# A change to a kernel

A Trainium2 kernel in raw Bass. Each change is traced through the code before it is run; then its result is given, and at the end why.

## The inputs

The reference program's inputs, by name, type and shape:

~~~text
x: float32 [6250, 256]
src: int32 [106250]
dst: int32 [106250]
L0_gnn_W1: float32 [256, 256]
L0_gnn_b1: float32 [256]
L0_gnn_W2: float32 [256, 256]
L0_gnn_b2: float32 [256]
L0_mix_Wq: float32 [256, 256]
L0_mix_Wkv: float32 [512, 256]
L0_mix_Wproj: float32 [256, 256]
L0_mix_bproj: float32 [256]
L0_ffn_router_w: float32 [32, 256]
L0_ffn_router_b: float32 [32]
L0_ffn_W1: float32 [32, 256, 64]
L0_ffn_b1: float32 [32, 64]
L0_ffn_W2: float32 [32, 64, 256]
L0_ffn_b2: float32 [32, 256]
~~~

## The kernel

This version passes the check below. Parts that the changes do not touch are left out, as marked.

~~~python
from contextlib import ExitStack
import concourse.bass as bass
from concourse import mybir
ALU = mybir.AluOpType
ACT = mybir.ActivationFunctionType
F32 = mybir.dt.float32
I32 = mybir.dt.int32
# ... lines 8 to 14 stand in the diff
G = NS // 2
PASS = 5
# ... lines 17 to 22 stand in the diff
    eng.wait_ge(sem, value)
def run(eng, n, stages, peel=4):
    lag = max(l for l, _ in stages)
    half = (n - peel) // 2
    def static(step):
        for l, work in stages:
            if 0 <= step - l < n:
                work(step - l, (step - l) % 2)
    for step in range(peel):
        static(step)
    with eng.Fori(0, half) as i:
        for u in range(2):
            for l, work in stages:
                work(i * 2 + (peel + u - l), (peel + u - l) % 2)
    for step in range(peel + 2 * half, n + lag):
        static(step)
def gps_layer(nc, x, src, dst, wkv, wyz, wq, wproj, bias3, rw, rb, w1, b1, w2, b2, out):
    y_table = nc.dram_tensor("y_table", [N, D], F32).ap()
    with ExitStack() as ctx:
        def sb(name, shape, dt=F32):
            return ctx.enter_context(nc.sbuf_tensor(name, shape, dt))
# ... lines 44 to 163 stand in the diff
            sp.dma_start(w2_sb, w2.rearrange("(j p) d -> p j d", p=128)).then_inc(s_f, 16)
            sp.dma_start(rw_sb[:], rw.rearrange("(c p) o -> p c o", p=128)).then_inc(s_f, 16)
            sp.dma_start(rb_sb[:], rb.rearrange("n -> () n").to_broadcast([128, NE])).then_inc(s_f, 16)
            sp.dma_start(b1_sb[:], b1).then_inc(s_f, 16)
            sp.dma_start(b2_sb[:], b2).then_inc(s_f, 16)
            for k in range(5):
                sp.wait_ge(f_y, 10 * (k + 1))
                for a, b in HALVES:
                    sp.dma_start(o_v[a:b, 10 * k:10 * k + 10], x_sb[a:b, 10 * k:10 * k + 10]).then_inc(f_out, 16)
# ... lines 173 to 197 stand in the diff
                gp.tensor_scalar(ve[:, par:par + 1], mv[:, par, 1:2], EPS, None, ALU.add).then_inc(p_ve, 1)
                gp.wait_ge(p_ve, s + 1)
                gp.tensor_tensor(rs[:, par:par + 1], ve[:, par:par + 1], mhalf[0:NB], ALU.pow).then_inc(v_rs, 1)
                gp.wait_ge(v_xn, s + 1)
# ... lines 202 to 248 stand in the diff
                act.copy(xt[:, par], ps[:, par, 0:250].rearrange("p (c n) -> p c n", c=2)).then_inc(a_xt, 1)
                act.copy(xnT[:, :, bass.ds(s * NB, NB)], ps[:, par, 0:250].rearrange("p (c n) -> p c n", c=2)).then_inc(a_xt2, 1)
            def kv_act(s, par):
                act.wait_ge(pe_kv, s + 1)
# ... lines 253 to 259 left out
                act.activation(kx[:, par], km[:, par], ACT.Exp).then_inc(a_kx, 1)
            run(act, NS, [(0, xt_copy), (1, kv_act)])
            def q_exp(g, par):
                act.wait_ge(v_qm, g + 1)
# ... lines 264 to 269 stand in the diff
                act.wait_ge(f_h, g * JH)
                act.wait_ge(f_lg, g * 2)
                act.copy(xfT[:].rearrange("p c t n -> p (c t n)"), ps[:, 0, 0:500]).then_inc(f_xt, 1)
                act.wait_ge(f_ot, g + 1)
                act.copy(oeT[:].rearrange("p t n -> p (t n)"), ps[0:NE, 1, 0:250]).then_inc(f_os, 1)
                act.wait_ge(f_o, g * 2)
                for j in range(JH):
                    act.wait_ge(f_h, g * JH + j + 1)
                    act.activation(hs[:, j, :], ps[:, 2 + j % 2, 0:250], ACT.Relu, bias=b1_sb[:, j:j + 1]).then_inc(f_hs, 1)
            with act.Fori(0, G) as g:
# ... lines 280 to 286 stand in the diff
                wait(pe, a_xt2, s - 1)
                for c in range(2):
                    mm = pe.transpose(ps[:, par, c * NB:(c + 1) * NB], xn[:, par, c * 128:(c + 1) * 128], ident[0:NB, 0:NB])
                mm.then_inc(pe_tr, 1)
            def kvyz(s, par):
# ... lines 292 to 299 left out
                for c in range(2):
                    mm = pe.matmul(ps[0:NB, 4 + par, :], xt[:, par, c, :], wyz_sb[:, c, :], start=(c == 0), stop=(c == 1))
                mm.then_inc(pe_yz, 1)
            def context(s, par):
                pe.wait_ge(v_kf, s + 1)
                pe.wait_ge(a_v, s + 1)
                for c in range(2):
                    mm = pe.matmul(ps[:, 6 + c, 0:129], kf[:, par, c * 128:(c + 1) * 128], vv[:, par, c * 129:(c + 1) * 129],
                                   start=False, stop=False, skip_group_check=True) if not (isinstance(s, int) and s in (0, NS - 1)) else \
                        pe.matmul(ps[:, 6 + c, 0:129], kf[:, par, c * 128:(c + 1) * 128], vv[:, par, c * 129:(c + 1) * 129],
# ... lines 310 to 316 stand in the diff
            pe.wait_ge(v_ct, 1)
            for c in range(2):
                mm = pe.matmul(ps[:, 1, c * 256:(c + 1) * 256], cbdT[:, c, :], wp_sb[:, c, :], start=True, stop=True)
            mm.then_inc(pe_m, 1)
# ... lines 321 to 337 left out
            def att(g, par):
                pe.wait_ge(v_qs, g + 1)
                wait(pe, v_at, g - 1)
                for t in range(2):
                    for o in range(2):
                        mm = pe.matmul(ps[0:NB, 6 + par, t * 256:(t + 1) * 256],
                                       qs[par][:, o * 250 + t * NB:o * 250 + (t + 1) * NB], msb[:, o, :],
                                       start=(o == 0), stop=(o == 1))
# ... lines 346 to 351 stand in the diff
                    pe.wait_ge(v_oh, it * UN + k + 1)
                    for c in range(PASS):
                        mm = pe.matmul(ps[0:NB, c, 0:D + 1], oneh[:, k % 2, c * NB:(c + 1) * NB], grow[:, k, :],
# ... lines 355 to 368 stand in the diff
                for c in range(2):
                    for t in range(2):
                        mm = pe.transpose(ps[:, 0, c * 250 + t * NB:c * 250 + (t + 1) * NB], fxf[:, t, c * 128:(c + 1) * 128],
                                          ident[0:NB, 0:NB])
                mm.then_inc(f_tr, 1)
                pe.wait_ge(f_xt, g + 1)
                for t in range(2):
                    for c in range(2):
                        mm = pe.matmul(ps[0:NB, 1, t * NE:(t + 1) * NE], xfT[:, c, t, :], rw_sb[:, c, :], start=(c == 0), stop=(c == 1))
# ... lines 378 to 392 left out
                for t in range(2):
                    for j in range(JH):
                        pe.matmul(ps[0:NB, 4 + t, 0:D], hs[:, j, t * NB:(t + 1) * NB], w2_sb[:, j, :], start=(j == 0), stop=False)
                    pe.matmul(ps[0:NB, 4 + t, 0:D], oeT[:, t, :], b2_sb[:], start=False, stop=True).then_inc(f_o, 1)
            with pe.Fori(0, G) as g:
# ... lines 398 to 405 stand in the diff
            v.tensor_tensor(bias[:], biast[:], bias_sb[:, 2], ALU.add).then_inc(v_bias, 1)
            v.wait_ge(s_in, 32)
            def norm(s, par):
                wait(v, v_rs, s - 1)
# ... lines 410 to 418 left out
            def kv_dve(s, par):
# ... lines 420 to 423 left out
                v.wait_ge(p_b, s + 1)
                v.tensor_tensor(x_sb[:, s, :], x_sb[:, s, :], ps[0:NB, 4 + par, 256:512], ALU.add).then_inc(v_base, 1)
                v.wait_ge(a_kx, s + 1)
                wait(v, pe_cx, s - 1)
# ... lines 428 to 440 stand in the diff
            v.tensor_copy(msb[:].rearrange("p c n -> p (c n)"), ps[:, 1, :]).then_inc(v_m, 1)
            def q_min(g, par):
                v.wait_ge(pe_q, g + 1)
                wait(v, a_qx, g - 1)
# ... lines 445 to 448 left out
            def q_scale(g, par):
# ... lines 450 to 454 left out
                wait(v, pe_at, g - 1)
                v.tensor_tensor(qs[par], qf[par], qm2[par], ALU.mult).then_inc(v_qs, 1)
            def base(g, par):
                v.wait_ge(pe_at, g + 1)
# ... lines 459 to 502 stand in the diff
                    v.bn_aggr(fmv[:, t], fst[:, t]).then_inc(f_ag, 1)
                    v.wait_ge(f_ag, s + 1)
                    v.wait_ge(f_rs, s + 1)
# ... lines 506 to 553 left out
~~~

## The check

Each version is built for the chip and then run in the instruction-level simulator with its race detector on. The run must end, and the outputs must be finite and agree with the reference within bounds. A version can fail by a data race, a semaphore race, a deadlock, NaN or inf, wrong values, a read of memory that it has not written, or a refusal by the build. The simulator fills memory that was never written with NaN and refuses most reads of bytes that still belong to an earlier tile.

## Change 1, to the kernel above

~~~diff
--- before.py
+++ after.py
@@ -8,7 +8,15 @@
 U32 = mybir.dt.uint32
 N, D = 6250, 256
 NB, NS = 125, 50
-E, EC = 106250, 832
+E = 106250
+GC = 15
+NG = 56
+GE = 128 * GC
+EC = NG * GC
+NI = NS // 2
+NW = NI * GC
+QP = NG // 2
+RING = 4
 HEADS, DH = 8, 32
 NE, H = 32, 64
 JH = NE * H // 128
@@ -17,6 +25,8 @@
 UN = 8
 EPS = 1e-5
 BIG = 1e30
+BF16 = mybir.dt.bfloat16
+F32R = mybir.dt.float32r
 def wait(eng, sem, value):
     if isinstance(value, int) and value <= 0:
         return
@@ -44,120 +54,170 @@
         def sem(name):
             return ctx.enter_context(nc.semaphore(name))
         ps = ctx.enter_context(nc.psum_tensor("ps", [128, 8, 512], F32))
-        arena = sb("arena", [128, 6000])
-        def part(at, p, *shape):
-            size = 1
-            for k in shape:
-                size *= k
-            names = [f"a{k}" for k in range(len(shape))]
-            flat = arena[0:p, at:at + size]
-            if len(shape) == 1:
-                return flat
-            return flat.rearrange(f"p ({' '.join(names)}) -> p {' '.join(names)}", **{m: k for m, k in zip(names, shape)})
         x_sb = sb("x_sb", [NB, NS, D])
-        agg_sb = sb("agg_sb", [NB, NS, D + 1])
-        xnT = sb("xnT", [128, 2, N])
-        wkv_sb = part(0, 128, 2, 2 * D)
-        wyz_sb = part(1024, 128, 2, 2 * D)
-        wq_sb = sb("wq_sb", [128, 2, D])
-        wp_sb = sb("wp_sb", [128, 2, D])
-        bias_sb = sb("bias_sb", [128, 3, D])
-        bias = sb("bias", [128, D])
-        biast = sb("biast", [128, D])
+        routed = sb("routed", [128, 2, NI, NG])
         ident = sb("ident", [128, 128])
-        st = sb("st", [NB, 2, 6])
-        mv = sb("mv", [NB, 2, 2])
-        rs = sb("rs", [NB, 2])
-        ve = sb("ve", [NB, 2])
         mhalf = sb("mhalf", [128, 1])
-        xn = part(2048, NB, 2, D)
-        xt = part(2560, 128, 2, 2, NB)
-        km = part(3060, NB, 2, D)
-        kx = part(3572, NB, 2, D)
-        kf = part(4084, NB, 2, D)
-        vv = part(4596, NB, 2, D + 2)
-        cx = sb("cx", [128, 2, 129])
-        cbd = sb("cbd", [128, 2, 128])
-        cbdT = sb("cbdT", [128, 2, 128])
-        hmask = sb("hmask", [128, 128])
-        hm0 = sb("hm0", [128, 128])
-        ksb = sb("ksb", [128, 2, 128])
-        msb = sb("msb", [128, 2, D])
-        src_i = sb("src_i", [128, EC], I32)
-        dst_i = sb("dst_i", [128, EC], I32)
-        srcf = src_i[:, :].bitcast(F32)
-        nodes = sb("nodes", [128, PASS, NB])
-        ixb = sb("ixb", [128, 2, UN // 2], U32)
-        grow = part(0, 128, UN, D + 1)
-        oneh = part(2056, 128, 2, PASS * NB)
+        iota_b = sb("iota_b", [128, 256], BF16)
+        window_ix = sb("window_ix", [128, NG], U32)
+        fits = sb("fits", [1, 1], I32)
+        phase = ExitStack()
+        def pb(name, shape, dt=F32):
+            return phase.enter_context(nc.sbuf_tensor(name, shape, dt))[:]
+        src_i = pb("src_i", [128, EC], I32)
+        dst_i = pb("dst_i", [128, EC], I32)
+        sf, df, tf = pb("sf", [128, EC]), pb("df", [128, EC]), pb("tf", [128, EC])
+        bi = pb("bi", [128, EC], I32)
+        bf, tile_f, blk, vs, vd = (pb(n, [128, EC]) for n in ("bf", "tile_f", "blk", "vs", "vd"))
+        valid = pb("valid", [128, EC])
+        base_f = pb("base_f", [128, NG])
+        pcol = pb("pcol", [128, 1])
+        win_f = pb("win_f", [128, NG])
+        iota_i = pb("iota_i", [128, NI])
+        iota_r = pb("iota_r", [128, 128], BF16)
+        restart = pb("restart", [128, NW], BF16)
+        before = pb("before", [128, 128], BF16)
+        ident_b = pb("ident_b", [128, 128], BF16)
+        ones_f = pb("ones_f", [128, 128])
+        ohI = [pb(f"ohI{k}", [128, NW], BF16) for k in range(2)]
+        pre = [pb(f"pre{k}", [128, NW], BF16) for k in range(2)]
+        prod = [pb(f"prod{k}", [128, NW]) for k in range(2)]
+        vals = [pb(f"vals{k}", [128, GC, 2, NI], BF16) for k in range(2)]
+        ohr = [pb(f"ohr{k}", [128, GC, 128], BF16) for k in range(2)]
+        rank = pb("rank", [128, EC])
+        top = pb("top", [128, 4])
+        good = pb("good", [128, 4])
+        phase.close()
+        agg_sb = pb("agg_sb", [NB, NS, D + 1])
+        xnT = pb("xnT", [128, 2, N])
+        wkv_sb = pb("wkv_sb", [128, 2, 2 * D])
+        wyz_sb = pb("wyz_sb", [128, 2, 2 * D])
+        wq_sb = pb("wq_sb", [128, 2, D])
+        wp_sb = pb("wp_sb", [128, 2, D])
+        bias_sb = pb("bias_sb", [128, 3, D])
+        bias = pb("bias", [128, D])
+        biast = pb("biast", [128, D])
+        st = pb("st", [NB, 2, 6])
+        mv = pb("mv", [NB, 2, 2])
+        rs = pb("rs", [NB, 2])
+        ve = pb("ve", [NB, 2])
+        xn = pb("xn", [NB, 2, D])
+        xt = pb("xt", [128, 2, 2, NB])
+        km = pb("km", [NB, 2, D])
+        kx = km
+        kf = pb("kf", [NB, 2, D])
+        vv = pb("vv", [NB, 2, D + 2])
+        cx = pb("cx", [128, 2, 129])
+        cbd = pb("cbd", [128, 2, 128])
+        cbdT = pb("cbdT", [128, 2, 128])
+        hmask = pb("hmask", [128, 128])
+        hm0 = pb("hm0", [128, 128])
+        ksb = pb("ksb", [128, 2, 128])
+        msb = pb("msb", [128, 2, D])
+        qm = [pb(f"qm{k}", [128, 500])[:] for k in range(2)]
+        qx = qm
+        dn = [pb(f"dn{k}", [128, 500])[:] for k in range(2)]
+        qm2 = dn
+        qf = [pb(f"qf{k}", [128, 500])[:] for k in range(2)]
+        qs = [wkv_sb[:, k, 0:500] for k in range(2)]
+        phase.close()
+        y_hi = pb("y_hi", [128, NG, D + 2], F32R)
+        y_lo = pb("y_lo", [128, NG, D], F32R)
+        raw = pb("raw", [128, 4, D])
+        wix = pb("wix", [128, 2, 4], U32)
+        cnt_T = [pb(f"cnt_T{k}", [128, 2, 2, 128], F32R) for k in range(2)]
+        oht = pb("oht", [128, RING, 2, 128], BF16)
+        ohs = pb("ohs", [128, RING, 2, 256], BF16)
+        cm = pb("cm", [NB, 2])
+        cr = pb("cr", [NB, 2])
+        phase.close()
+        agg2 = pb("agg2", [NB, NS, D + 1])
+        src2 = pb("src2", [128, EC], I32)
+        dst2 = pb("dst2", [128, EC], I32)
+        srcf = pb("srcf", [128, EC])
+        nodes = pb("nodes", [128, PASS, NB])
+        ixb = pb("ixb", [128, 2, UN // 2], U32)
+        grow = pb("grow", [128, UN, D + 1])
+        oneh = pb("oneh", [128, 2, PASS * NB])
+        rc = pb("rc", [NB, NS])
+        rc0 = pb("rc0", [NB, NS])
+        phase.close()
+        w1_sb = pb("w1_sb", [128, 2, NE * H])
+        w2_sb = pb("w2_sb", [128, JH, D])
+        hs = pb("hs", [128, JH, 250])
+        off0 = pb("off0", [NE, NE * H])
+        rw_sb = pb("rw_sb", [128, 2, NE])
+        rb_sb = pb("rb_sb", [128, NE])
+        b1_sb = pb("b1_sb", [128, JH])
+        b2_sb = pb("b2_sb", [NE, D])
+        iota_e = pb("iota_e", [128, NE])
+        xfT = pb("xfT", [128, 2, 2, NB])
+        lg = pb("lg", [NB, 2, NE])
+        mx = pb("mx", [NB, 2, 8])
+        mi = pb("mi", [NB, 2, 8], U32)
+        mf = pb("mf", [NB, 2, 1])
+        oe = pb("oe", [NB, 2, NE])
+        oeT = pb("oeT", [NE, 2, NB])
+        fst = pb("fst", [NB, 2, 6])
+        fmv = pb("fmv", [NB, 2, 2])
+        frs = pb("frs", [NB, 2])
+        fve = pb("fve", [NB, 2])
+        fxf = pb("fxf", [NB, 2, D])
+        phase.close()
         s_in, s_w, s_id, s_c = sem("s_in"), sem("s_w"), sem("s_id"), sem("s_c")
         v_bias, v_st, v_ag, v_rs, v_xn = sem("v_bias"), sem("v_st"), sem("v_ag"), sem("v_rs"), sem("v_xn")
         p_b, pe_tr, a_xt, a_xt2, pe_kv, pe_yz = sem("p_b"), sem("pe_tr"), sem("a_xt"), sem("a_xt2"), sem("pe_kv"), sem("pe_yz")
         v_km, a_kx, v_kf, a_v, a_y, v_base, pe_cx = (sem(n) for n in ("v_km", "a_kx", "v_kf", "a_v", "a_y", "v_base", "pe_cx"))
-        y_out, v_cx, v_cm, pe_ct, v_ct, pe_m, v_m = (sem(n) for n in ("y_out", "v_cx", "v_cm", "pe_ct", "v_ct", "pe_m", "v_m"))
+        y_out, v_cx, v_bd, pe_ct, v_ct, pe_m, v_m = (sem(n) for n in ("y_out", "v_cx", "v_bd", "pe_ct", "v_ct", "pe_m", "v_m"))
         pe_q, v_qm, a_qx, v_qf, pe_dn, v_dn, v_rc, v_qs, pe_at, v_at = (sem(n) for n in (
             "pe_q", "v_qm", "a_qx", "v_qf", "pe_dn", "v_dn", "v_rc", "v_qs", "pe_at", "v_at"))
         s_e, v_e, p_ix, p_z, v_sub, v_oh, pe_e, pe_pass, v_agg = (sem(n) for n in (
             "s_e", "v_e", "p_ix", "p_z", "v_sub", "v_oh", "pe_e", "pe_pass", "v_agg"))
         g_in = [sem(f"g_in{k}") for k in range(UN)]
-        s_f, p_ve = sem("s_f"), sem("p_ve")
+        s_f, p_ve, p_k = sem("s_f"), sem("p_ve"), sem("p_k")
         f_c, f_rc, f_x1, f_st, f_ag, f_rs, f_xf = (sem(n) for n in ("f_c", "f_rc", "f_x1", "f_st", "f_ag", "f_rs", "f_xf"))
         f_tr, f_xt, f_lg, f_lb, f_mx, f_ix, f_if, f_oh, f_ot, f_os, f_h, f_hs, f_o, f_r, f_y = (sem(n) for n in (
             "f_tr", "f_xt", "f_lg", "f_lb", "f_mx", "f_ix", "f_if", "f_oh", "f_ot", "f_os", "f_h", "f_hs", "f_o", "f_r", "f_y"))
         f_out = sem("f_out")
         alone_v, alone_gp = sem("alone_v"), sem("alone_gp")
-        xnT_flat = xnT[:, :, :].rearrange("p a b -> p (a b)")
-        w1_sb = xnT_flat[:, 0:2 * NE * H].rearrange("p (c j) -> p c j", c=2)
-        w2_sb = xnT_flat[:, 4096:4096 + JH * D].rearrange("p (j d) -> p j d", j=JH)
-        hs = xnT_flat[:, 8192:8192 + JH * 250].rearrange("p (j n) -> p j n", j=JH)
-        rw_sb = sb("rw_sb", [128, 2, NE])
-        rb_sb = sb("rb_sb", [128, NE])
-        b1_sb = sb("b1_sb", [128, JH])
-        b2_sb = sb("b2_sb", [NE, D])
-        off0 = part(3306, NE, NE * H)
-        iota_e = sb("iota_e", [128, NE])
-        rc = sb("rc", [NB, NS])
-        rc0 = sb("rc0", [NB, NS])
-        xfT = sb("xfT", [128, 2, 2, NB])
-        lg = sb("lg", [NB, 2, NE])
-        mx = sb("mx", [NB, 2, 8])
-        mi = sb("mi", [NB, 2, 8], U32)
-        mf = sb("mf", [NB, 2, 1])
-        oe = sb("oe", [NB, 2, NE])
-        oeT = sb("oeT", [NE, 2, NB])
-        fst = sb("fst", [NB, 2, 6])
-        fmv = sb("fmv", [NB, 2, 2])
-        frs = sb("frs", [NB, 2])
-        fxf = sb("fxf", [NB, 2, D])
-        qm = [part(0 + 500 * k, 128, 500) for k in range(2)]
-        qx = [part(1000 + 500 * k, 128, 500) for k in range(2)]
-        qf = [part(2000 + 500 * k, 128, 500) for k in range(2)]
-        dn = [part(3000 + 500 * k, 128, 500) for k in range(2)]
-        qs = [part(4000 + 500 * k, 128, 500) for k in range(2)]
-        qm2 = [part(5000 + 500 * k, 128, 500) for k in range(2)]
+        r_ld, r_pad, r_v, pe_base, r_fit, pe_fit = (sem(n) for n in ("r_ld", "r_pad", "r_v", "pe_base", "r_fit", "pe_fit"))
+        r_oh, r_pre, pe_rk, r_prod, r_r, r_ohr, p_val, pe_rt, a_rv, r_ready = (sem(n) for n in (
+            "r_oh", "r_pre", "pe_rk", "r_prod", "r_r", "r_ohr", "p_val", "pe_rt", "a_rv", "r_ready"))
+        w_ix, a_hi, v_lo, v_o, pe_a, a_cn, pe_d, v_cm, v_cr, v_ev, x1_ready = (sem(n) for n in (
+            "w_ix", "a_hi", "v_lo", "v_o", "pe_a", "a_cn", "pe_d", "w_cm", "w_cr", "v_ev", "x1_ready"))
+        p_one, b_rc, b_x1, q_c = sem("p_one"), sem("b_rc"), sem("b_x1"), sem("q_c")
+        w_in = [sem(f"w_in{k}") for k in range(4)]
         x_v = x.rearrange("(b s) d -> b s d", s=NS)
         y_v = y_table.rearrange("(b s) d -> b s d", s=NS)
         o_v = out.rearrange("(b s) d -> b s d", s=NS)
         HALVES = ((0, 112), (112, NB))
         block = ctx.enter_context(nc.Block())
+        def load_edges(eng, t_src, t_dst, done):
+            last = E - (NG - 1) * GE
+            rows = last // GC
+            for t, w in ((t_src, src), (t_dst, dst)):
+                eng.dma_start(t[:, 0:(NG - 1) * GC].rearrange("p (g c) -> p g c", c=GC),
+                              w[0:(NG - 1) * GE].rearrange("(g p c) -> p g c", p=128, c=GC)).then_inc(done, 16)
+                eng.dma_start(t[0:rows, (NG - 1) * GC:EC],
+                              w[(NG - 1) * GE:(NG - 1) * GE + rows * GC].rearrange("(p c) -> p c", c=GC)).then_inc(done, 16)
+                eng.dma_start(t[rows:rows + 1, (NG - 1) * GC:(NG - 1) * GC + last - rows * GC],
+                              w[(NG - 1) * GE + rows * GC:E].rearrange("(p c) -> p c", p=1)).then_inc(done, 16)
         @block.sync
         def _(sp):
+            sp.wait_ge(r_pad, 2)
+            load_edges(sp, src_i, dst_i, r_ld)
             for a, b in HALVES:
                 sp.dma_start(x_sb[a:b], x_v[a:b]).then_inc(s_in, 16)
+            sp.wait_ge(r_fit, 1)
+            sp.wait_ge(a_rv, NG)
             for k, (t, w) in enumerate(((wkv_sb, wkv), (wyz_sb, wyz), (wq_sb, wq), (wp_sb, wproj))):
                 sp.dma_start(t[:], w.rearrange("(c p) o -> p c o", p=128)).then_inc(s_w, 16)
             sp.dma_start(bias_sb[:], bias3.rearrange("a d -> () a d").to_broadcast([128, 3, D])).then_inc(s_w, 16)
-            full = E // EC
-            sp.wait_ge(v_e, 2)
-            for t, w in ((src_i, src), (dst_i, dst)):
-                sp.dma_start(t[0:full], w[0:full * EC].rearrange("(p c) -> p c", c=EC)).then_inc(s_e, 16)
-                sp.dma_start(t[full:full + 1, 0:E - full * EC],
-                             w[full * EC:E].rearrange("(p c) -> p c", p=1)).then_inc(s_e, 16)
             for k in range(5):
                 sp.wait_ge(a_y, 10 * (k + 1))
                 for a, b in HALVES:
                     sp.dma_start(y_v[a:b, 10 * k:10 * k + 10], agg_sb[a:b, 10 * k:10 * k + 10, 0:D]).then_inc(y_out, 16)
-            sp.wait_ge(pe_q, G)
+            sp.wait_ge(x1_ready, 1)
             for c in range(2):
                 sp.dma_start(w1_sb[:, c].rearrange("p (e h) -> p e h", e=NE),
                              w1[:, c * 128:(c + 1) * 128].rearrange("e p h -> p e h")).then_inc(s_f, 16)
@@ -173,25 +233,44 @@
             sp.wait_ge(f_out, 160)
         @block.gpsimd
         def _(gp):
-            gp.memset(ident[:], 0.0).then_inc(s_id, 1)
+            gp.memset(src_i[:], -1).then_inc(r_pad, 1)
+            gp.memset(dst_i[:], 0).then_inc(r_pad, 1)
+            gp.memset(ident[:], 0.0).then_inc(q_c, 1)
+            gp.memset(ident_b[:], 0.0).then_inc(q_c, 1)
+            gp.memset(before[:], 1.0).then_inc(q_c, 1)
+            gp.memset(ones_f[:], 1.0).then_inc(q_c, 1)
+            gp.memset(restart[:], 1.0).then_inc(q_c, 1)
+            gp.memset(mhalf[:], -0.5).then_inc(q_c, 1)
+            gp.wait_ge(q_c, 6)
+            for m in (ident, ident_b):
+                gp.affine_select(out=m[:], in_=m[:], compare_op=ALU.not_equal, fill=1.0, base=0,
+                                 pattern=[[-1, 128]], channel_multiplier=1).then_inc(q_c, 1)
+            gp.affine_select(out=before[:], in_=before[:], compare_op=ALU.is_gt, fill=0.0, base=0,
+                             pattern=[[1, 128]], channel_multiplier=-1).then_inc(q_c, 1)
+            gp.memset(restart[:].rearrange("p (i c) -> p i c", c=GC)[:, :, 0:1], 0.0).then_inc(q_c, 1)
+            for t, pattern, base, mult in ((iota_b, [[1, 256]], 1, 0), (iota_r, [[1, 128]], 0, 0),
+                                           (iota_i, [[1, NI]], 0, 0), (pcol, [[1, 1]], 0, 1)):
+                gp.iota(t[:], pattern, base=base, channel_multiplier=mult, allow_small_or_imprecise_dtypes=True).then_inc(q_c, 1)
+            def values(g, par):
+                gp.wait_ge(r_oh, g + 1)
+                wait(gp, pe_rt, g - 1)
+                hot = ohI[par][:].rearrange("p (i c) -> p c i", c=GC)
+                for k, t in enumerate((vd, vs)):
+                    col = t[:, bass.ds(g * GC, GC)].rearrange("p (c a) -> p c a", a=1).to_broadcast([128, GC, NI])
+                    gp.tensor_tensor(vals[par][:, :, k, :], hot, col, ALU.mult).then_inc(p_val, 1)
+            run(gp, NG, [(0, values)])
+            gp.wait_ge(r_fit, 1)
+            gp.wait_ge(a_rv, NG)
             gp.memset(hm0[:], 1.0).then_inc(s_id, 1)
+            gp.memset(vv[:], 1.0).then_inc(s_id, 1)
             gp.wait_ge(s_id, 2)
-            gp.affine_select(out=ident[:], in_=ident[:], compare_op=ALU.not_equal, fill=1.0, base=0,
-                             pattern=[[-1, 128]], channel_multiplier=1).then_inc(s_id, 1)
             gp.affine_select(out=hm0[:].rearrange("p (a b) -> p a b", b=DH), in_=hm0[:].rearrange("p (a b) -> p a b", b=DH),
                              compare_op=ALU.is_ge, fill=0.0, base=0,
                              pattern=[[-DH, 128 // DH], [0, DH]], channel_multiplier=1).then_inc(s_id, 1)
-            gp.wait_ge(s_id, 4)
+            gp.wait_ge(s_id, 3)
             gp.affine_select(out=hmask[:].rearrange("p (a b) -> p a b", b=DH), in_=hm0[:].rearrange("p (a b) -> p a b", b=DH),
                              compare_op=ALU.is_ge, fill=0.0, base=DH - 1,
                              pattern=[[DH, 128 // DH], [0, DH]], channel_multiplier=-1).then_inc(s_id, 1)
-            gp.iota(nodes[:], [[1, PASS], [NS, NB]], base=0, channel_multiplier=0,
-                    allow_small_or_imprecise_dtypes=True).then_inc(s_id, 1)
-            gp.iota(iota_e[:], [[1, NE]], base=0, channel_multiplier=0,
-                    allow_small_or_imprecise_dtypes=True).then_inc(s_id, 1)
-            gp.memset(vv[:], 1.0).then_inc(s_id, 1)
-            gp.memset(mhalf[:], -0.5).then_inc(s_id, 1)
-            gp.wait_ge(s_id, 9)
             def add_bias(s, par):
                 gp.wait_ge(v_ag, s + 1)
                 gp.sem_inc(alone_gp, 1)
@@ -202,47 +281,73 @@
                 gp.tensor_tensor(x_sb[:, s, :], x_sb[:, s, :], bias[0:NB], ALU.add).then_inc(p_b, 1)
             gp.wait_ge(v_bias, 2)
             run(gp, NS, [(0, add_bias)])
-            gp.wait_ge(s_e, 64)
             gp.wait_ge(y_out, 160)
             gp.wait_ge(v_at, G)
-            gp.memset(grow[:], 1.0).then_inc(s_c, 1)
-            gp.memset(off0[:], 0.0).then_inc(s_c, 1)
-            gp.wait_ge(s_c, 2)
+            fast = gp.value_load(fits[0:1, 0:1], min_val=0, max_val=1)
+            with gp.If(fast == 1):
+                gp.memset(y_hi[:, :, D:D + 2], 1.0).then_inc(p_one, 1)
+                with gp.Fori(0, NG // 4) as j:
+                    gp.tensor_copy(wix[:, 0, :], window_ix[:, bass.ds(j * 4, 4)]).then_inc(w_ix, 1)
+                    gp.wait_ge(w_ix, j + 1)
+                    for k in range(4):
+                        gp.wait_ge(v_lo, j * 4)
+                        gp.sem_inc(alone_gp, 1)
+                        gp.indirect_dma_start(raw[:, k, :], None, y_table,
+                                              bass.IndirectOffsetOnAxis(ap=wix[:, 0, k:k + 1], axis=0)).then_inc(w_in[k], 16)
+            with gp.If(fast == 0):
+                gp.memset(src2[:], -1).then_inc(s_c, 1)
+                gp.memset(dst2[:], 0).then_inc(s_c, 1)
+                gp.memset(grow[:], 1.0).then_inc(s_c, 1)
+                gp.iota(nodes[:], [[1, PASS], [NS, NB]], base=0, channel_multiplier=0,
+                        allow_small_or_imprecise_dtypes=True).then_inc(s_c, 1)
+                gp.wait_ge(s_c, 4)
+                load_edges(gp, src2, dst2, s_e)
+                gp.wait_ge(s_e, 96)
+                def gather(it, j, first):
+                    for hf in range(2):
+                        if not first:
+                            for k in range(UN // 2):
+                                gp.wait_ge(g_in[hf * UN // 2 + k], it * 16)
+                        gp.tensor_copy(ixb[:, hf, :], dst2[:, bass.ds(j * UN + hf * (UN // 2), UN // 2)]).then_inc(p_ix, 1)
+                        gp.wait_ge(p_ix, it * 2 + hf + 1)
+                        for k in range(UN // 2):
+                            kk = hf * (UN // 2) + k
+                            if not first:
+                                gp.wait_ge(pe_e, it * UN - (UN - kk - 1))
+                            gp.sem_inc(alone_gp, 1)
+                            gp.indirect_dma_start(grow[:, kk, 0:D], None, y_table,
+                                                  bass.IndirectOffsetOnAxis(ap=ixb[:, hf, k:k + 1], axis=0)
+                                                  ).then_inc(g_in[kk], 16)
+                STEPS = EC // UN
+                gather(0, 0, True)
+                with gp.Fori(1, STEPS) as j:
+                    gather(j, j, False)
+                with gp.Fori(1, NS // PASS) as r:
+                    with gp.Fori(0, STEPS) as j:
+                        gather(r * STEPS + j, j, False)
+            gp.wait_ge(x1_ready, 1)
+            gp.memset(off0[:], 0.0).then_inc(p_k, 1)
+            gp.iota(iota_e[:], [[1, NE]], base=0, channel_multiplier=0, allow_small_or_imprecise_dtypes=True).then_inc(p_k, 1)
+            gp.wait_ge(p_k, 2)
             gp.affine_select(out=off0[:].rearrange("p (a b) -> p a b", b=H), in_=off0[:].rearrange("p (a b) -> p a b", b=H),
                              compare_op=ALU.is_equal, fill=-BIG, base=0,
-                             pattern=[[-1, NE], [0, H]], channel_multiplier=1).then_inc(s_c, 1)
-            def gather(it, j, first):
-                for hf in range(2):
-                    if not first:
-                        for k in range(UN // 2):
-                            gp.wait_ge(g_in[hf * UN // 2 + k], it * 16)
-                    gp.tensor_copy(ixb[:, hf, :], dst_i[:, bass.ds(j * UN + hf * (UN // 2), UN // 2)]).then_inc(p_ix, 1)
-                    gp.wait_ge(p_ix, it * 2 + hf + 1)
-                    for k in range(UN // 2):
-                        kk = hf * (UN // 2) + k
-                        if not first:
-                            gp.wait_ge(pe_e, it * UN - (UN - kk - 1))
-                        gp.sem_inc(alone_gp, 1)
-                        gp.indirect_dma_start(grow[:, kk, 0:D], None, y_table,
-                                              bass.IndirectOffsetOnAxis(ap=ixb[:, hf, k:k + 1], axis=0)
-                                              ).then_inc(g_in[kk], 16)
-            STEPS = EC // UN
-            gather(0, 0, True)
-            with gp.Fori(1, STEPS) as j:
-                gather(j, j, False)
-            with gp.Fori(1, NS // PASS) as r:
-                with gp.Fori(0, STEPS) as j:
-                    gather(r * STEPS + j, j, False)
+                             pattern=[[-1, NE], [0, H]], channel_multiplier=1).then_inc(p_k, 1)
             with gp.Fori(0, G) as g:
                 for t in range(2):
                     gp.wait_ge(f_ag, g * 2 + t + 1)
                     gp.sem_inc(alone_gp, 1)
-                    gp.tensor_scalar(ve[:, t:t + 1], fmv[:, t, 1:2], EPS, None, ALU.add).then_inc(p_ve, 1)
+                    gp.tensor_scalar(fve[:, t:t + 1], fmv[:, t, 1:2], EPS, None, ALU.add).then_inc(p_ve, 1)
                     gp.wait_ge(p_ve, g * 2 + t + 1 + NS)
-                    gp.tensor_tensor(frs[:, t:t + 1], ve[:, t:t + 1], mhalf[0:NB], ALU.pow).then_inc(f_rs, 1)
+                    gp.tensor_tensor(frs[:, t:t + 1], fve[:, t:t + 1], mhalf[0:NB], ALU.pow).then_inc(f_rs, 1)
         @block.scalar
         def _(act):
-            act.wait_ge(s_id, 8)
+            def store_slots(g, par):
+                act.wait_ge(pe_rt, g + 1)
+                act.copy(routed[:, :, :, bass.ds(g, 1)].rearrange("p k i a -> p k (i a)"),
+                         ps[:, 2 + par, 0:2 * NI].rearrange("p (k i) -> p k i", k=2)).then_inc(a_rv, 1)
+            run(act, NG, [(0, store_slots)])
+            act.wait_ge(r_fit, 1)
+            act.wait_ge(s_id, 4)
             def xt_copy(s, par):
                 act.wait_ge(pe_tr, s + 1)
                 wait(act, pe_yz, s - 1)
@@ -264,6 +369,27 @@
                 wait(act, v_qf, g - 1)
                 act.activation(qx[par], qm[par], ACT.Exp).then_inc(a_qx, 1)
             run(act, G, [(0, q_exp)])
+            def high(q):
+                for t in range(2):
+                    k = (2 * q + t) % 4 if isinstance(q, int) else t
+                    act.wait_ge(w_in[k], 16 * ((2 * q + t) // 4 + 1))
+                    act.copy(y_hi[:, 2 * q + t, 0:D], raw[:, k, :]).then_inc(a_hi, 1)
+            def counts(n, par):
+                act.wait_ge(pe_a, n + 1)
+                wait(act, pe_d, n - 1)
+                act.copy(cnt_T[par][:].rearrange("p t h n -> p (t h n)"), ps[:, par, :]).then_inc(a_cn, 1)
+            act.wait_ge(v_at, G)
+            fast = act.value_load(fits[0:1, 0:1], min_val=0, max_val=1)
+            with act.If(fast == 1):
+                for q in range(QP):
+                    high(q)
+                    if q >= 2:
+                        counts(q - 2, q % 2)
+                for q in range(QP - 2, QP):
+                    counts(q, q % 2)
+                with act.Fori(QP // 4, NI * QP // 4) as m:
+                    for u in range(4):
+                        counts(m * 4 + u, u % 2)
             act.wait_ge(s_f, 112)
             def xf_copy(g, par):
                 act.wait_ge(f_tr, g + 1)
@@ -280,7 +406,30 @@
                 xf_copy(g, 0)
         @block.tensor
         def _(pe):
-            pe.wait_ge(s_id, 8)
+            pe.wait_ge(q_c, 14)
+            pe.wait_ge(r_v, 1)
+            pe.matmul(ps[:, 4, 0:NG], ones_f[0:1, :], df[0:1, :].rearrange("p (g c) -> p g c", c=GC)[:, :, 0:1].rearrange("p g a -> p (g a)"),
+                      start=True, stop=True).then_inc(pe_base, 1)
+            def ranks(g, par):
+                pe.wait_ge(r_pre, g + 1)
+                wait(pe, r_prod, g - 1)
+                total = pre[par][:].rearrange("p (i c) -> p i c", c=GC)[:, :, GC - 1:GC].to_broadcast([128, NI, GC])
+                pe.matmul(ps[:, par, 0:NW], before[:], total, start=True, stop=False)
+                pe.matmul(ps[:, par, 0:NW], ident_b[:], pre[par][:], start=False, stop=True).then_inc(pe_rk, 1)
+            def route(g, par):
+                pe.wait_ge(r_ohr, g + 1)
+                pe.wait_ge(p_val, g * 2 + 2)
+                wait(pe, a_rv, g - 1)
+                for c in range(GC):
+                    mm = pe.matmul(ps[:, 2 + par, 0:2 * NI], ohr[par][:, c, :], vals[par][:, c].rearrange("p k i -> p (k i)"),
+                                   start=(c == 0), stop=(c == GC - 1))
+                mm.then_inc(pe_rt, 1)
+            run(pe, NG, [(0, ranks), (1, route)])
+            pe.wait_ge(r_ready, 1)
+            pe.matmul(ps[0:1, 5, 0:1], good[:, 3:4], ones_f[:, 0:1], start=True, stop=True).then_inc(pe_fit, 1)
+            pe.wait_ge(r_fit, 1)
+            pe.wait_ge(a_rv, NG)
+            pe.wait_ge(s_id, 4)
             pe.wait_ge(s_w, 80)
             def tr(s, par):
                 pe.wait_ge(v_xn, s + 1)
@@ -310,7 +459,7 @@
                                   start=(s == 0), stop=(s == NS - 1), skip_group_check=True)
                 mm.then_inc(pe_cx, 1)
             run(pe, NS, [(0, tr), (1, kvyz), (2, context)])
-            pe.wait_ge(v_cm, 4)
+            pe.wait_ge(v_bd, 4)
             for c in range(2):
                 mm = pe.transpose(ps[:, 0, c * 128:(c + 1) * 128], cbd[:, c, :], ident[:])
             mm.then_inc(pe_ct, 1)
@@ -346,6 +495,47 @@
                 mm.then_inc(pe_at, 1)
             run(pe, G, [(0, q), (1, den), (2, att)])
             pe.wait_ge(v_at, G)
+            def count(n, buf, par):
+                pe.wait_ge(v_o, n + 1)
+                wait(pe, a_cn, n - 1)
+                for t in range(2):
+                    mm = pe.matmul(ps[:, par, t * 256:(t + 1) * 256], oht[:, buf, t, :], ohs[:, buf, t, :], start=True, stop=True)
+                mm.then_inc(pe_a, 1)
+            def add_up(n, q, par, first, last):
+                pe.wait_ge(a_cn, n + 1)
+                for t in range(2):
+                    g = q * 2 + t
+                    for h in range(2):
+                        w = cnt_T[par][:, t, h, 0:NB + 1]
+                        pe.matmul(ps[0:NB + 1, 2 + h, 0:D + 2], w, y_hi[:, g, :], start=(first and t == 0), stop=False)
+                        mm = pe.matmul(ps[0:NB + 1, 2 + h, 0:D], w, y_lo[:, g, :], start=False, stop=(last and t == 1))
+                mm.then_inc(pe_d, 1)
+            def block_sums(i, n0, windows):
+                def ready(q):
+                    if windows:
+                        pe.wait_ge(v_lo, q * 2 + 2)
+                        if q == 0:
+                            pe.wait_ge(p_one, 1)
+                for q in range(4):
+                    count(n0 + q, q, q % 2)
+                    if q:
+                        if q == 1 and not windows:
+                            pe.wait_ge(v_ev, i)
+                        ready(q - 1)
+                        add_up(n0 + (q - 1), q - 1, (q - 1) % 2, q == 1, False)
+                with pe.Fori(1, QP // 4) as m:
+                    for u in range(4):
+                        count(n0 + m * 4 + u, u, u % 2)
+                        if windows:
+                            pe.wait_ge(v_lo, m * 8 + u * 2)
+                        add_up(n0 + m * 4 + (u - 1), m * 4 + (u - 1), (u - 1) % 2, False, False)
+                ready(QP - 1)
+                add_up(n0 + (QP - 1), QP - 1, (QP - 1) % 2, False, True)
+            fast = pe.value_load(fits[0:1, 0:1], min_val=0, max_val=1)
+            with pe.If(fast == 1):
+                block_sums(0, 0, True)
+                with pe.Fori(1, NI) as i:
+                    block_sums(i, i * QP, False)
             def edges(it, first, last):
                 for k in range(UN):
                     pe.wait_ge(g_in[k], it * 16 + 16)
@@ -355,14 +545,16 @@
                                        start=(first and k == 0), stop=(last and k == UN - 1), skip_group_check=True)
                     mm.then_inc(pe_e, 1)
             STEPS = EC // UN
-            with pe.Fori(0, NS // PASS) as r:
-                pe.wait_ge(v_agg, r)
-                edges(r * STEPS, True, False)
-                with pe.Fori(1, STEPS - 1) as j:
-                    edges(r * STEPS + j, False, False)
-                edges(r * STEPS + (STEPS - 1), False, True)
-            pe.wait_ge(v_agg, NS // PASS)
-            pe.wait_ge(s_c, 3)
+            with pe.If(fast == 0):
+                pe.wait_ge(s_c, 4)
+                with pe.Fori(0, NS // PASS) as r:
+                    pe.wait_ge(v_agg, r)
+                    edges(r * STEPS, True, False)
+                    with pe.Fori(1, STEPS - 1) as j:
+                        edges(r * STEPS + j, False, False)
+                    edges(r * STEPS + (STEPS - 1), False, True)
+            pe.wait_ge(x1_ready, 1)
+            pe.wait_ge(p_k, 3)
             pe.wait_ge(s_f, 112)
             def ffn(g):
                 pe.wait_ge(f_xf, g * 2 + 2)
@@ -398,8 +590,70 @@
                 ffn(g)
         @block.vector
         def _(v):
-            v.memset(src_i[:], -1).then_inc(v_e, 1)
-            v.memset(dst_i[:], 0).then_inc(v_e, 1)
+            steps = [0]
+            def then(ins):
+                steps[0] += 1
+                ins.then_inc(r_v, 1)
+                v.wait_ge(r_v, steps[0])
+            v.wait_ge(r_ld, 96)
+            then(v.tensor_copy(df[:], dst_i[:]))
+            then(v.tensor_copy(sf[:], src_i[:]))
+            then(v.tensor_scalar(tf[:], sf[:], -(NS - 1) / 2, 1.0 / NS, ALU.add, ALU.mult))
+            then(v.tensor_copy(bi[:], tf[:]))
+            then(v.tensor_copy(bf[:], bi[:]))
+            then(v.scalar_tensor_tensor(tile_f[:], bf[:], -float(NS), sf[:], ALU.mult, ALU.add))
+            then(v.tensor_scalar(tf[:], tile_f[:], 0.5, -0.25, ALU.mult, ALU.add))
+            then(v.tensor_copy(bi[:], tf[:]))
+            then(v.tensor_copy(blk[:], bi[:]))
+            then(v.scalar_tensor_tensor(tf[:], blk[:], -2.0, tile_f[:], ALU.mult, ALU.add))
+            then(v.scalar_tensor_tensor(tf[:], tf[:], 128.0, bf[:], ALU.mult, ALU.add))
+            then(v.tensor_scalar(vs[:], tf[:], 1.0, None, ALU.add))
+            then(v.tensor_scalar(valid[:], sf[:], 0.0, None, ALU.is_ge))
+            then(v.tensor_scalar(tf[:], valid[:], -1000.0, 1000.0, ALU.mult, ALU.add))
+            then(v.tensor_tensor(blk[:], blk[:], tf[:], ALU.add))
+            v.wait_ge(pe_base, 1)
+            then(v.tensor_copy(base_f[:], ps[:, 4, 0:NG]))
+            then(v.tensor_tensor(tf[:].rearrange("p (g c) -> p g c", c=GC), df[:].rearrange("p (g c) -> p g c", c=GC),
+                                 base_f[:].rearrange("p (g a) -> p g a", a=1).to_broadcast([128, NG, GC]), ALU.subtract))
+            then(v.tensor_scalar(vd[:], tf[:], 1.0, None, ALU.add))
+            then(v.tensor_tensor(tf[:], tf[:], valid[:], ALU.mult))
+            then(v.tensor_reduce(top[:, 0:1], tf[:], mybir.AxisListType.X, ALU.max))
+            then(v.tensor_reduce(top[:, 1:2], tf[:], mybir.AxisListType.X, ALU.min))
+            then(v.tensor_scalar(win_f[:], base_f[:], pcol[:, 0:1], float(N - 1), ALU.add, ALU.min))
+            then(v.tensor_copy(window_ix[:], win_f[:]))
+            v.wait_ge(q_c, 14)
+            def hot_block(g, par):
+                wait(v, p_val, 2 * (g - 1))
+                col = blk[:, bass.ds(g * GC, GC)].rearrange("p (a c) -> p a c", a=1).to_broadcast([128, NI, GC])
+                v.tensor_tensor(ohI[par][:].rearrange("p (i c) -> p i c", c=GC), col,
+                                iota_i[:].rearrange("p (i a) -> p i a", a=1).to_broadcast([128, NI, GC]), ALU.is_equal).then_inc(r_oh, 1)
+                v.wait_ge(r_oh, g + 1)
+                wait(v, pe_rk, g - 1)
+                v.sem_inc(alone_v, 1)
+                v.tensor_tensor_scan(pre[par][:], restart[:], ohI[par][:], 0.0, ALU.mult, ALU.add).then_inc(r_pre, 1)
+            def hot_rank(g, par):
+                v.wait_ge(pe_rk, g + 1)
+                v.scalar_tensor_tensor(prod[par][:], ps[:, par, 0:NW], -1.0, ohI[par][:], ALU.add, ALU.mult).then_inc(r_prod, 1)
+                v.wait_ge(r_prod, g + 1)
+                wait(v, pe_rt, g - 1)
+                v.tensor_reduce(rank[:, bass.ds(g * GC, GC)], prod[par][:].rearrange("p (i c) -> p c i", c=GC),
+                                mybir.AxisListType.X, ALU.add).then_inc(r_r, 1)
+                v.wait_ge(r_r, g + 1)
+                for c in range(GC):
+                    last = v.tensor_scalar(ohr[par][:, c, :], iota_r[:], rank[:, bass.ds(g * GC + c, 1)], None, ALU.is_equal)
+                last.then_inc(r_ohr, 1)
+            run(v, NG, [(0, hot_block), (1, hot_rank)])
+            v.wait_ge(r_r, NG)
+            then(v.tensor_reduce(top[:, 2:3], rank[:], mybir.AxisListType.X, ALU.max))
+            then(v.tensor_scalar(good[:, 0:1], top[:, 0:1], 127.0, None, ALU.is_le))
+            then(v.tensor_scalar(good[:, 1:2], top[:, 1:2], 0.0, None, ALU.is_ge))
+            then(v.tensor_scalar(good[:, 2:3], top[:, 2:3], 127.0, None, ALU.is_le))
+            then(v.tensor_tensor(good[:, 0:1], good[:, 0:1], good[:, 1:2], ALU.mult))
+            v.tensor_tensor(good[:, 3:4], good[:, 0:1], good[:, 2:3], ALU.mult).then_inc(r_ready, 1)
+            v.wait_ge(pe_fit, 1)
+            v.tensor_scalar(fits[:], ps[0:1, 5, 0:1], 128.0, None, ALU.is_equal).then_inc(r_fit, 1)
+            v.wait_ge(r_fit, 1)
+            v.wait_ge(a_rv, NG)
             v.wait_ge(s_w, 80)
             v.tensor_tensor(biast[:], bias_sb[:, 0], bias_sb[:, 1], ALU.add).then_inc(v_bias, 1)
             v.wait_ge(v_bias, 1)
@@ -428,13 +682,13 @@
                 v.scalar_tensor_tensor(kf[:, par], ps[0:NB, 2 + par, 0:256], 0.0, kx[:, par], ALU.max, ALU.add).then_inc(v_kf, 1)
             run(v, NS, [(0, norm), (1, kv_dve)])
             v.wait_ge(pe_cx, NS)
-            v.wait_ge(s_id, 8)
+            v.wait_ge(s_id, 4)
             for c in range(2):
                 v.tensor_copy(cx[:, c], ps[:, 6 + c, 0:129]).then_inc(v_cx, 1)
             v.wait_ge(v_cx, 2)
             for c in range(2):
-                v.tensor_tensor(cbd[:, c], cx[:, c, 0:128], hmask[:], ALU.mult).then_inc(v_cm, 1)
-                v.tensor_scalar(ksb[:, c], hmask[:], cx[:, c, 128:129], None, ALU.mult).then_inc(v_cm, 1)
+                v.tensor_tensor(cbd[:, c], cx[:, c, 0:128], hmask[:], ALU.mult).then_inc(v_bd, 1)
+                v.tensor_scalar(ksb[:, c], hmask[:], cx[:, c, 128:129], None, ALU.mult).then_inc(v_bd, 1)
             v.wait_ge(pe_ct, 1)
             v.tensor_copy(cbdT[:].rearrange("p c n -> p (c n)"), ps[:, 0, 0:256]).then_inc(v_ct, 1)
             v.wait_ge(pe_m, 1)
@@ -459,44 +713,80 @@
                 v.tensor_tensor(x_sb[:, bass.ds(g * 2, 2), :], x_sb[:, bass.ds(g * 2, 2), :],
                                 ps[0:NB, 6 + par, :].rearrange("p (t d) -> p t d", t=2), ALU.add).then_inc(v_at, 1)
             run(v, G, [(0, q_min), (1, q_scale), (2, base)])
-            v.wait_ge(s_e, 64)
-            v.tensor_copy(srcf[:], src_i[:]).then_inc(v_sub, 1)
             v.wait_ge(v_at, G)
-            v.wait_ge(v_sub, 1)
-            v.wait_ge(y_out, 160)
-            STEPS = EC // UN
-            def hot(it, j, first):
-                for k in range(UN):
-                    if not (first and k < 2):
+            def low(q):
+                for t in range(2):
+                    v.wait_ge(a_hi, 2 * q + t + 1)
+                    v.tensor_tensor(y_lo[:, 2 * q + t, :], raw[:, (2 * q + t) % 4, :], y_hi[:, 2 * q + t, 0:D].bitcast(F32),
+                                    ALU.subtract).then_inc(v_lo, 1)
+            def hot_slots(n, q, buf, i):
+                wait(v, pe_a, n - (RING - 1))
+                for t in range(2):
+                    c = i * NG + q * 2 + t
+                    v.tensor_scalar(oht[:, buf, t, :], iota_b[:, 0:128], routed[:, 0].rearrange("p i g -> p (i g)")[:, bass.ds(c, 1)],
+                                    None, ALU.is_equal)
+                    last = v.tensor_scalar(ohs[:, buf, t, :], iota_b[:], routed[:, 1].rearrange("p i g -> p (i g)")[:, bass.ds(c, 1)],
+                                           None, ALU.is_equal)
+                last.then_inc(v_o, 1)
+            def means(i):
+                v.wait_ge(pe_d, i * QP + QP)
+                v.tensor_scalar(cm[:], ps[0:NB, 2:4, D], 1.0, None, ALU.max).then_inc(v_cm, 1)
+                v.wait_ge(v_cm, i + 1)
+                v.reciprocal(cr[:], cm[:]).then_inc(v_cr, 1)
+                v.wait_ge(v_cr, i + 1)
+                for h in range(2):
+                    last = v.scalar_tensor_tensor(x_sb[:, i * 2 + h, :], ps[0:NB, 2 + h, 0:D], cr[:, h:h + 1], x_sb[:, i * 2 + h, :],
+                                                  ALU.mult, ALU.add)
+                last.then_inc(v_ev, 1)
+            fast = v.value_load(fits[0:1, 0:1], min_val=0, max_val=1)
+            with v.If(fast == 1):
+                for q in range(QP):
+                    hot_slots(q, q, q % RING, 0)
+                    low(q)
+                with v.Fori(1, NI) as i:
+                    for q in range(RING):
+                        hot_slots(i * QP + q, q, q, i)
+                    means(i - 1)
+                    with v.Fori(1, QP // RING) as m:
+                        for u in range(RING):
+                            hot_slots(i * QP + m * RING + u, m * RING + u, u, i)
+                means(NI - 1)
+                v.wait_ge(v_ev, NI)
+            with v.If(fast == 0):
+                v.wait_ge(s_c, 4)
+                v.wait_ge(s_e, 96)
+                v.tensor_copy(srcf[:], src2[:]).then_inc(v_sub, 1)
+                STEPS = EC // UN
+                def hot(it, j):
+                    for k in range(UN):
                         v.wait_ge(pe_e, it * UN + k - 1)
-                    v.tensor_scalar(oneh[:, k % 2], nodes[:].rearrange("p a b -> p (a b)"),
-                                    srcf[:, bass.ds(j * UN + k, 1)], None, ALU.is_equal).then_inc(v_oh, 1)
-            with v.Fori(0, NS // PASS) as r:
-                v.wait_ge(v_sub, r + 1)
-                for k in range(2):
-                    v.wait_ge(pe_e, r * STEPS * UN)
-                    v.tensor_scalar(oneh[:, k], nodes[:].rearrange("p a b -> p (a b)"), srcf[:, k:k + 1], None, ALU.is_equal).then_inc(v_oh, 1)
-                for k in range(2, UN):
-                    v.wait_ge(pe_e, r * STEPS * UN + (k - 1))
-                    v.tensor_scalar(oneh[:, k % 2], nodes[:].rearrange("p a b -> p (a b)"), srcf[:, k:k + 1], None, ALU.is_equal).then_inc(v_oh, 1)
-                with v.Fori(1, STEPS) as j:
-                    hot(r * STEPS + j, j, False)
-                v.wait_ge(pe_e, r * STEPS * UN + STEPS * UN)
-                v.tensor_copy(agg_sb[:, bass.ds(r * PASS, PASS), :], ps[0:NB, 0:PASS, 0:D + 1]).then_inc(v_agg, 1)
-                v.wait_ge(v_oh, r * STEPS * UN + STEPS * UN)
-                v.tensor_scalar(srcf[:], srcf[:], -float(PASS), None, ALU.add).then_inc(v_sub, 1)
-            v.wait_ge(v_agg, NS // PASS)
-            v.tensor_scalar(rc0[:], agg_sb[:, :, D], 1.0, None, ALU.max).then_inc(f_rc, 1)
-            v.wait_ge(f_rc, 1)
-            v.reciprocal(rc[:], rc0[:]).then_inc(f_rc, 1)
-            v.wait_ge(f_rc, 2)
+                        v.tensor_scalar(oneh[:, k % 2], nodes[:].rearrange("p a b -> p (a b)"),
+                                        srcf[:, bass.ds(j * UN + k, 1)], None, ALU.is_equal).then_inc(v_oh, 1)
+                with v.Fori(0, NS // PASS) as r:
+                    v.wait_ge(v_sub, r + 1)
+                    for k in range(UN):
+                        v.wait_ge(pe_e, r * STEPS * UN + (k - 1 if k >= 2 else 0))
+                        v.tensor_scalar(oneh[:, k % 2], nodes[:].rearrange("p a b -> p (a b)"), srcf[:, k:k + 1], None, ALU.is_equal).then_inc(v_oh, 1)
+                    with v.Fori(1, STEPS) as j:
+                        hot(r * STEPS + j, j)
+                    v.wait_ge(pe_e, r * STEPS * UN + STEPS * UN)
+                    v.tensor_copy(agg2[:, bass.ds(r * PASS, PASS), :], ps[0:NB, 0:PASS, 0:D + 1]).then_inc(v_agg, 1)
+                    v.wait_ge(v_oh, r * STEPS * UN + STEPS * UN)
+                    v.tensor_scalar(srcf[:], srcf[:], -float(PASS), None, ALU.add).then_inc(v_sub, 1)
+                v.wait_ge(v_agg, NS // PASS)
+                v.tensor_scalar(rc0[:], agg2[:, :, D], 1.0, None, ALU.max).then_inc(b_rc, 1)
+                v.wait_ge(b_rc, 1)
+                v.reciprocal(rc[:], rc0[:]).then_inc(b_rc, 1)
+                v.wait_ge(b_rc, 2)
+                with v.Fori(0, NS) as t:
+                    v.scalar_tensor_tensor(x_sb[:, t, :], agg2[:, t, 0:D], rc[:, bass.ds(t, 1)], x_sb[:, t, :], ALU.mult, ALU.add).then_inc(b_x1, 1)
+                v.wait_ge(b_x1, NS)
+            v.sem_inc(x1_ready, 1)
             v.wait_ge(s_f, 112)
+            v.wait_ge(p_k, 3)
             with v.Fori(0, G) as g:
                 for t in range(2):
                     s = g * 2 + t
-                    v.scalar_tensor_tensor(x_sb[:, s, :], agg_sb[:, s, 0:D], rc[:, bass.ds(s, 1)], x_sb[:, s, :], ALU.mult, ALU.add).then_inc(f_x1, 1)
-                    v.wait_ge(f_x1, s + 1)
-                    v.sem_inc(alone_v, 1)
                     v.bn_stats(fst[:, t], x_sb[:, s, :]).then_inc(f_st, 1)
                     v.wait_ge(f_st, s + 1)
                     v.sem_inc(alone_v, 1)
~~~

### Trace

1. Hunks in order.
 - Constants: E=106250, GC=15, NG=56, GE=1920, EC=840, NI=25, NW=375, QP=28, RING=4, plus BF16 and F32R.
 - Allocation: `arena` goes. `pb` tensors on `phase` are freed and reallocated as five overlapping sets (routing, attention, fast sums, slow sums, FFN). `kx=km`, `qx=qm`, `qm2=dn`, `qs` in `wkv_sb`. New semaphores.
 - sync: edges load after `r_pad`, weights after `r_fit` and `a_rv`, FFN weights after `x1_ready`.
 - gpsimd: constants on `q_c`, `values`, window gathers through `wix` and `raw`, and a slow branch.
 - scalar: `store_slots`, `high`, `counts`.
 - tensor: `ranks`, `route`, `count`, `add_up`; banks 0 to 5.
 - vector: edge arithmetic, `hot_block`, `hot_rank`, fit test, `low`, `hot_slots`, `means`, slow branch.

2. Does the space fit? Permanent bytes per partition: 51200 + 11200 + 512 + 4 + 512 + 224 + 4 = 63656. Attention set: agg_sb 51400, xnT 50000, wkv and wyz 8192, wq and wp 4096, biases 5120, st/mv/rs/ve 80, xn/xt/km/kf/vv 10208, cx to msb 7176, qm/dn/qf 12000, sum 148272. Total 211928 against about 208 KiB. The margin is about 900 bytes; rounding each tensor to 32 bytes costs a few hundred. Fast sums: y_hi 57792, y_lo 57344, raw 4096, wix 32, cnt_T 4096, oht 2048, ohs 4096, about 129.5 KB, smaller. It fits.

3. Constants. `q_c` counts 6 memsets, 2 + 1 selects, 1 memset and 4 iotas = 14, which matches `wait_ge(q_c, 14)`. The vector engine reads `pcol` before its own `q_c` wait. Is that unordered? It first passes `v.wait_ge(pe_base, 1)`, and the PE issued that matmul after `pe.wait_ge(q_c, 14)`. Ordered. Edges: 55*1920=105600, leaving 650, 43 full rows and 5 more. Six DMAs give `r_ld` 96, and both fills precede them by `r_pad` 2.

4. Routing pipeline. At g=2, `hot_block` rewrites ohI[0] after `p_val` >= 2, so both `values` of g=0 are done; pre[0] after `pe_rk` >= 1. PE bank 0 at g=2 waits `r_prod` >= 1; bank 2 waits `a_rv` >= 1. ohr[0] and vals[0] wait `pe_rt` >= 1. The same offsets hold at g=30 and g=55. `before[k,m]`=1 for m>k, so rank is the exclusive partition prefix plus the inclusive run minus one. bf16 values: vd reaches 128, vs reaches 253, both exact below 256. Empty slots hold 0, which `iota_b`, starting at 1, never matches.

5. Handover to attention. Every engine waits `r_fit` 1 and `a_rv` 56. These follow the last route matmul, the last gpsimd product and the fit matmul, so the old set is idle. `s_id` reaches 2+1+1 = 4 as waited. `km` in place: km[par] of s is rewritten after kv_dve(s-1) waited `pe_cx` >= s-2, which implies the kf read of s-2 is complete. `qs` in wkv_sb is written after `pe_cx` NS, past all wkv reads. Several middle lines here are left out and are not judged.

6. Handover to the fast sums. `y_hi` covers agg_sb, still read by the y stores. gpsimd waits `y_out` 160 and `v_at` 25; scalar writes y_hi only after `w_in`, which follows. Vector writes oht and ohs after `v_at`, over xt, km, kf and vv, all consumed by then. Closed.

7. Counts by number. `hot_slots(4)` refills buffer 0 after `pe_a` >= 1; n=31 waits 28. `count(2)` waits `a_cn` 1. `counts(2)` waits `pe_d` 1. `add_up` of q=m*4+u-1 needs v_lo 2q+2 = 8m+2u, as written. Scalar covers n=0..27, then Fori(7,175) covers 28..699 = 25*28. `means(0)` waits `pe_d` 28 and the PE waits `v_ev` 1 before restarting banks 2 and 3. Could startup stall? high(2) needs windows 4 and 5, hence v_lo 4, which low(0) and low(1) give with no wait on counts. No cycle.

8. Gather loop, by hand. j=0: `gp.tensor_copy(wix[:, 0, :], window_ix[:, bass.ds(j * 4, 4)]).then_inc(w_ix, 1)`, wait `w_ix` 1, `v_lo` >= 0 four times, four indirect DMAs whose offsets are `wix[:, 0, k:k + 1]`, incrementing w_in[0..3]. j=1: the first instruction is again the copy into `wix[:, 0, :]`. What orders it after the offset reads of the four DMAs of j=0? `wait_ge(w_ix, 1)` covers only the copy. `wait_ge(v_lo, 4)`, which would imply all four gathers landed, stands after this copy, inside the k loop. At the copy of j=1 the last v_lo threshold passed is 0; at j=7 it is 24, covering DMAs of j<=5 only, while those of j=6 are open. No `w_in` wait stands on gpsimd at all.

9. Does the second plane of `wix` help? It is [128, 2, 4], but both the copy and the DMAs use index 0, so the bytes are identical each trip. Does queue order help? The Trainium skill (GPSIMD Engine Reference) states that consecutive Pool instructions are no barrier between the Q7 cores, and that a core starts the next instruction as soon as its share is done. It puts SWDGE descriptor generation on a pair of those cores, while all eight run the copy. So cores can overwrite offsets that the pair has yet to read. By contrast, `gather` in the slow branch waits `g_in` of its half before rewriting `ixb`; a fast-path counterpart is absent.

10. Remaining places. `raw[:, k]` is safe: `v_lo` >= 4j covers the scalar and vector reads. The FFN set begins after `x1_ready`, issued after `v_ev` 25. `p_k` reaches 3 as waited. `add_up` ends on columns 0:D while the group opened on 0:D+2; the bank is the same, and the Trainium skill says last_mm has no effect on hardware. The legality of a memset to F32R is not settled by any printed line.

11. Weighing. The arithmetic, counters and space hold. The fault met first is the write of `wix[:, 0, :]` at j=1 against the offset reads of the indirect DMAs of j=0, with no semaphore between, on the fast path that fitting edges take. Doubt remains only over whether the detector attributes the offset read to the DMA's open interval, and over the builder's view of F32R. Forecast: a data race on `wix`.

Verdict before the run: it fails with a data race (chance of passing: 25 in 100).

### Result

The version was refused by the build.

~~~text
AssertionError: memset: ap has dtype dt.float32r, which MEMSET cannot write (the compiler back end fails NEFF generation with NCC_IXCG864, an ISA check); memset a float32 bitcast of the access pattern instead, ap.bitcast(dt.float32), which fills it with the constant's float32 bits (a float32r matmul truncates the low 12 mantissa bits of whatever the tile holds)
  line 841, in kernel: gps_layer(nc, *args)
  line 234, in gps_layer: @block.gpsimd
  line 288, in _: gp.memset(y_hi[:, :, D:D + 2], 1.0).then_inc(p_one, 1)
~~~

## Trying a fix

The message says that MEMSET cannot write an access pattern of dtype float32r, and names line 288, `gp.memset(y_hi[:, :, D:D + 2], 1.0).then_inc(p_one, 1)`. Change 1 allocates `y_hi` as `[128, NG, D + 2]` of `F32R`, so the slice of its two count columns keeps that dtype. Step 10 of the trace left exactly this point open. The build stops there, so nothing has run. The repair has to write the same 1.0 through a float32 view and leave `y_hi` itself `F32R` for the matmuls beside `cnt_T`. Changing the allocation would alter those operands; a bitcast at the memset touches only the refused operand. The low 12 mantissa bits of 1.0 are zero, so truncation loses nothing. No other printed memset writes an `F32R` tensor.

~~~diff
--- before.py
+++ after.py
@@ -286,5 +286,5 @@
             fast = gp.value_load(fits[0:1, 0:1], min_val=0, max_val=1)
             with gp.If(fast == 1):
-                gp.memset(y_hi[:, :, D:D + 2], 1.0).then_inc(p_one, 1)
+                gp.memset(y_hi[:, :, D:D + 2].bitcast(F32), 1.0).then_inc(p_one, 1)
                 with gp.Fori(0, NG // 4) as j:
                     gp.tensor_copy(wix[:, 0, :], window_ix[:, bass.ds(j * 4, 4)]).then_inc(w_ix, 1)
~~~

The memset now gets a float32 operand over the same bytes, with the view that `low` already takes of `y_hi`, so this refusal should go. No count and no space total changes. The larger risk is what the refusal hid: step 8 of the trace found that the copy into `wix[:, 0, :]` at j=1 has no wait on the four indirect DMAs of j=0. If the detector follows the offset read, a data race on `wix` shows next, which makes failure the likelier outcome. Chance of passing: 30 in 100.

The patched version failed with a data race.

~~~text
RaceCondition: Single-core race (core 0)
WRITE(wix) without proper synchronization with prior op READ(wix) that updates w_in0 to 16, but this WRITE only waited on w_in0 >= 0.
Prior Instruction I-296 :  PL DMACopy out=[dt.float32@raw_set:[[1024, 128], [1, 256]]] in=[dt.float32@y_table_set:[[256, 6250], [1, 256]], dt.uint32@wix_set:[[8, 128], [1, 1]], R[Pool_last_index_294]] queue=qPoolDynamic mode=Copy oob_is_err=True cce_op=AluOpType.bypass single_packet=False ant_dge_precooked=False  update:S[w_in0]+=16
Current Instruction I-282 :  PL TensorCopy out=[dt.uint32@wix_set:[[8, 128], [1, 4]]] in=[dt.uint32@window_ix_set:R[Pool_tmp_287][[56, 128], [1, 4]]]  update:S[w_ix]++1
~~~

### A second try, on top of the first

The first try's fault is gone: the memset now builds, and the run shows the fault it hid, the one step 8 of the trace found. The message names the WRITE of `wix` by the Pool TensorCopy that raises `w_ix`, and a prior READ of `wix` by the DMACopy that takes `w_in0` to 16, where the write had waited on `w_in0` only to 0. At j=1 the copy runs again into `wix[:, 0, :]`, while the four indirect DMAs of j=0 may still read their offsets there. `gp.wait_ge(v_lo, j * 4)` comes after that copy and guards `raw`, not `wix`. While every trip copies into `wix[:, 0, :]`, the repair must order the copy behind all four DMAs of the trip before. Waiting on each `w_in[k]` does this directly, as `gather` does with `g_in` before it rewrites `ixb`.

~~~diff
--- before.py
+++ after.py
@@ -288,4 +288,6 @@
                 gp.memset(y_hi[:, :, D:D + 2].bitcast(F32), 1.0).then_inc(p_one, 1)
                 with gp.Fori(0, NG // 4) as j:
+                    for k in range(4):
+                        gp.wait_ge(w_in[k], j * 16)
                     gp.tensor_copy(wix[:, 0, :], window_ix[:, bass.ds(j * 4, 4)]).then_inc(w_ix, 1)
                     gp.wait_ge(w_ix, j + 1)
~~~

Each of the four semaphores gains 16 per trip, so at trip j the value j*16 means that every earlier gather has completed and its offsets are read. The next increment of each is issued after the wait, so no semaphore race arises, and the gathers waited for need nothing later from gpsimd, so no cycle forms. No space changes. What remains is a fault further on, in the count sums, the FFN handover or the left-out lines, none of which has yet been reached. Chance of passing: 77 in 100.

The patched version passed the check.

The run confirms both patches together; the patched version was not run on a chip. The bitcast cures the refusal and keeps `y_hi` as `F32R`; the `w_in` waits cure the race. The second try counts the left-out lines among those not yet reached. That is wrong for the left-out lines of the attention phase: gpsimd waits for `y_out` 160 and `v_at` 25 before the gather loop, so they had run when the race was reported. What the second patch gives up is the overlap of the next copy into `wix` with the last trip's gathers, which the `v_lo` wait requires before the next gather anyway. Moving that wait ahead of the copy, or using both planes of `wix`, would be other mends.

## Why change 1 failed

The deciding rule comes from the build's message: a memset cannot write float32r. Before the change no printed tensor had that dtype, and the constant columns were filled in the float32 tensor `grow`.

The second rule is that the offsets of an indirect DMA are an operand it reads, so their bytes may be rewritten only once its completion is assured, in this kernel by a wait for its completion semaphore, directly or through a chain of waits such as the one behind `v_lo`. Before the change, `gather` kept it by waiting on `g_in` before it rewrote a half of `ixb`.

On a chip. The build refuses this version, so no program exists and nothing reaches a chip.

The trace in hindsight. Step 10 went wrong. It reached the right question, "The legality of a memset to F32R is not settled by any printed line", and left it open, and step 11 then ranked a data race above it. A refusal by the build comes before any race can be seen, so an open dtype question had to be weighed first. Step 1 also passed over this memset among the gpsimd changes. The printed code pointed at it: `y_hi` is declared `F32R`, this is the only printed memset on an F32R tensor, and `low` reads the same tensor through `.bitcast(F32)`.

Steps 8 and 9 named a second fault, and the run after the first try reported it, which also settles the doubt of step 11 about the detector. The thresholds hold on recount: 24 is the last `v_lo` value passed before the copy of j=7, which covers j<=5. The patched version waits on `w_in` instead. The byte sums of step 2 and the counts of steps 3, 4, 6 and 7 recount correctly.

Step 5 is off by one: `pe_cx` >= s-2 says that the contexts up to s-3 are done, so it does not imply that the `kf` instruction of s-2, which reads `kx[:, par]`, is complete. For a rewrite of `km[par]` by the vector engine itself, the printed lines show only its own program order, and some lines of `kv_dve` are left out. The in-place Exp on the scalar engine is ordered by its `pe_kv` wait, because the PE waits for the `v_kf` of s-2 in `context` before it issues `kvyz` of s. Step 5 is also wrong that every engine waits for `a_rv` 56: the scalar engine raises `a_rv` and waits only for `r_fit` 1 and `s_id` 4, and gpsimd raises `s_id` after its own `a_rv` wait. Step 6 names the wrong tensors under `oht` and `ohs`: by the printed sizes and order of allocation these lie over `km`, `kf`, `vv` and the start of `cx`, while `xt` lies under `cnt_T`. All of them are consumed by `v_at` 25. None of this had a part in either failure.

To carry over. When a change gives a tensor the dtype float32r, check each instruction that writes it, a constant fill above all: a memset must go through a float32 bitcast. Settle such a build question before ranking a race, and keep the race on the list, because the refusal can hide it.
